# A change to a kernel

A Trainium2 kernel in raw Bass. Each change is traced through the code before it is run; then its result is given, and at the end why.

## The inputs

From the reference program:

~~~python
kernel_name = 'mk_metaformer_d4_conv_nchw512_r4_a529e8'
~~~

The reference program's inputs, by name, type and shape:

~~~text
x: float32 [4, 128, 16, 16]
L0_conv_w_top: float32 [16, 128, 1, 1]
L0_conv_b_top: float32 [16]
L0_conv_w_center: float32 [16, 128, 1, 1]
L0_conv_b_center: float32 [16]
L0_conv_w_bottom: float32 [128, 128, 3, 3]
L0_conv_b_bottom: float32 [128]
L0_conv_w_out: float32 [128, 128, 3, 3]
L0_conv_b_out: float32 [128]
L0_ffn_gate_w: float32 [1, 128, 8]
L0_ffn_experts: float32 [8, 128, 128]
L1_conv_K_w: float32 [49, 128]
L1_conv_K_b: float32 [49]
L1_conv_conv0_w: float32 [128, 128]
L1_conv_conv0_b: float32 [128]
L1_conv_ln_w: float32 [128, 7, 7]
L1_conv_ln_b: float32 [128, 7, 7]
L1_conv_conv1_w: float32 [128, 128]
L1_conv_conv1_b: float32 [128]
L1_ffn_Wg: float32 [128, 8]
L1_ffn_W1: float32 [8, 128, 512]
L1_ffn_W2: float32 [8, 512, 128]
L2_conv_w_offset: float32 [3, 1, 3]
L2_conv_w_deform: float32 [1, 1, 3]
L2_conv_b_deform: float32 [1]
L2_ffn_Wg: float32 [128, 8]
L2_ffn_W1: float32 [8, 128, 512]
L2_ffn_b1: float32 [8, 512]
L2_ffn_W2: float32 [8, 512, 128]
L2_ffn_b2: float32 [8, 128]
L3_conv_conv_w: float32 [128, 1, 1, 1]
L3_conv_scale: float32 [1]
L3_conv_wf: float32 [1]
L3_ffn_w1: float32 [8, 128, 256]
L3_ffn_b1: float32 [8, 256]
L3_ffn_w2: float32 [8, 256, 128]
L3_ffn_b2: float32 [8, 128]
L3_ffn_wg: float32 [128, 8]
L3_ffn_bg: float32 [8]
~~~

## The kernel

This version passes the check below. Parts that the changes do not touch are left out, as marked.

~~~python
from contextlib import ExitStack
import numpy as np
import concourse.bass as bass
from concourse import mybir
F32 = mybir.dt.float32
F32R = mybir.dt.float32r
BF16 = mybir.dt.bfloat16
ALU = mybir.AluOpType
ACT = mybir.ActivationFunctionType
AX = mybir.AxisListType
C = 128
B = 4
SIDE = 16
PIX = SIDE * SIDE
N = B * PIX
HALF = N // 2
# ... lines 17 to 19 left out
E = 8
# ... lines 21 to 28 left out
FREQ = (GRID * GRID - 1) // 2
QF = -(-(1 + 3 * FREQ) // C)
PARAM = {}
for _name, _cols in [
    ("b_bottom", 1), ("b_out", 1), ("b_top", 1), ("b_center", 1), ("w_top", PAB), ("w_center", PAB),
    ("gate_w", E), ("K_w", KK), ("K_b", 1), ("conv0_w", C), ("conv0_b", 1), ("ln_w", KK), ("ln_b", KK),
    ("conv1_w", C), ("conv1_b", C), ("Wg1", E), ("w_offset", 9), ("w_deform", 3), ("b_deform", 1),
    ("Wg2", E), ("L2_b1", E * 4), ("L2_b2", E), ("conv_w", C), ("scale", 1), ("wf", 1),
    ("wg3", E), ("bg3", E), ("L3_b1", E * 2), ("L3_b2", E),
]:
    PARAM[_name] = (sum(c for _, c in PARAM.values()), _cols)
PARAM_COLS = sum(c for _, c in PARAM.values())
CONST = {}
for _name, _cols in [("center", C), ("mean", C), ("eps6", 1), ("eps5", 1), ("ident", C), ("ones", C),
                     ("minus_i", 1), ("shift", 3 * C), ("base", 3 * C)]:
    CONST[_name] = (sum(c for _, c in CONST.values()), _cols)
NORM_CONSTS = CONST["ident"][0]
CONST_COLS = sum(c for _, c in CONST.values())
BLOCKS = 6
UNITS = BLOCKS * E
WIDE = 4 * E
MOE = [
    dict(layer=1, ln=3, q=4, act="Silu", router="Wg1", b1=None, b2=None),
    dict(layer=2, ln=5, q=4, act="Gelu", router="Wg2", b1="L2_b1", b2="L2_b2"),
    dict(layer=3, ln=7, q=2, act="Relu", router="wg3", b1="L3_b1", b2="L3_b2"),
]
START_CLOCK = 7
LAST_COLUMNS = (slice(0, HALF // 2), slice(HALF // 2, HALF))
SLOTS = 4
EARLY = 4
LN_EPS = ["eps6", "eps5"] * 4
SIGNALS = [
# ... lines 61 to 67 stand in the diff
    "bottom_done", "bottom_biased", "bottom_turned", "bottom_ready", "mixed", "mix_added", "mix_hi", "mix_lo",
    "out_conv_done", "x1_ready",
    "gates_done", "expert_out", "expert_kept", "sink_in", "sink_sum", "plan_turned", "plan_ready",
    "gate_ready", "gated", "gated_sum", "pool_gated", "pool_sum",
    "picked", "picked_turned", "combined", "combined_turned", "x2_ready",
    "keys_done", "key_max", "key_exp", "key_diag", "key_turned", "key_ready", "img_turned", "img_ready_act", "img_ready_dve",
    "filt_done", "filt_in", "filt0_done", "stat_in", "stat_sum", "filt_rstd_ln", "filt_rstd", "filt_act", "filt1_done", "filt1_ready",
    "img_freq", "img_freq_kept", "filt_freq", "freq_mult", "img_back", "x3_ready",
    "pooled_in", "offset_done", "pos_ready", "dist_done", "hat_ready", "deform_done", "deform_exp", "x5_ready",
    "alpha_in", "one_added", "sal_done", "sal_rectified", "sal_ready", "sal_sig", "x7_ready",
    "logits_done", "exp_in", "exp_out", "routed", "route_turned", "rows_ready",
    "w_split", "hidden_sums", "hidden", "hidden_hi_act", "hidden_lo", "part_sums", "scaled",
    "state_added", "last_sums", "last_scaled", "last_added",
]
def metaformer(nc, dram, out):
    ctx = ExitStack()
    with ctx:
        def sb(name, shape, dt=F32, scope=ctx):
            return scope.enter_context(nc.sbuf_tensor(name, shape, dt))
        s = {name: ctx.enter_context(nc.semaphore(name)) for name in SIGNALS}
        x = sb("x", [C, N])
        xn = sb("xn", [C, N])
        xh = sb("xh", [C, N], F32R)
        xl = sb("xl", [C, N], F32R)
        sq = sb("sq", [C, N])
        rstd = sb("rstd", [C, N])
        par = sb("par", [C, PARAM_COLS])
        cst = sb("cst", [C, CONST_COLS])
        quiet = sb("quiet", [C, 512], BF16)
        wa = sb("wa", [C, E, 1024])
        dft_x = sb("dft_x", [C, 2, QF * C])
        dft_k = sb("dft_k", [KK, QF * C])
# ... lines 100 to 119 left out
            wb = sb("wb", [C, E, 1024], scope=scope)
        picked = bot[0:E, :]
        with ExitStack() as scope:
            img_t = sb("img_t", [C, TT, C], scope=scope)
            key_d = sb("key_d", [KK, B, KK], scope=scope)
            keye = sb("keye", [KK, N], scope=scope)
            key_t = sb("key_t", [C, TT, KK], scope=scope)
            filt = sb("filt", [C, 4, B, KK], scope=scope)
            filt_t = sb("filt_t", [KK, B * C], scope=scope)
            img_f = sb("img_f", [C, QF, B * C], scope=scope)
            prod_f = sb("prod_f", [C, QF, B * C], scope=scope)
        with ExitStack() as scope:
            hidh = sb("hidh", [C, 2, 4, 512], F32R, scope)
            hidl = sb("hidl", [C, 2, 4, 512], F32R, scope)
            rows = sb("rows", [E, N], scope=scope)
            scores_all = sb("scores_all", [C, SLOTS, HALF], scope=scope)
            parts = sb("parts", [C, 2, HALF], scope=scope)
            pos = sb("pos", [C, 6, C], scope=scope)
            hat = sb("hat", [C, 6, C], scope=scope)
            spread = sb("spread", [C, 2, C], scope=scope)
            wh_all = sb("wh_all", [C, E, 1024], F32R, scope)
            wl_all = sb("wl_all", [C, E, 1024], F32R, scope)
        fm = sq[:, 0:HALF]
        at = [0]
        def piece(cols, rows=C):
            at[0] += cols
            assert at[0] <= 1024
            return small[0:rows, at[0] - cols:at[0]]
        mx, mx4, mxd, nmx, es, rs = piece(4), piece(1, B), piece(4, B), piece(4), piece(4), piece(4)
        plan, r8, r8b, top8 = piece(64), piece(8), piece(8), piece(8, E)
        pick_w, cnt = piece(64), piece(8)
        kmx, kbias, kes, krs = [piece(4, KK) for _ in range(4)]
# ... lines 152 to 158 stand in the diff
            return par[0:rows, at0:at0 + cols]
        def k(name, rows=C):
            at0, cols = CONST[name]
            return cst[0:rows, at0:at0 + cols]
        ident = k("ident")
        def half(t, h):
            return t[:, h * HALF:(h + 1) * HALF]
        def bank(n, rows=C, cols=512, first=0):
            return ps[0:rows, n, first:first + cols]
        def f32(t):
            return t.bitcast(F32)
        def tiles(t):
            return t.rearrange("p (t e) -> p t e", e=E)
        def over(t, n):
            return t.unsqueeze(2).to_broadcast([t.shape[0], t.shape[1], n])
        def again(t, n):
            return t.unsqueeze(1).to_broadcast([t.shape[0], n, t.shape[1]])
        def inside(t, b):
# ... lines 177 to 182 stand in the diff
            return 2 + h if n < 3 else 5 if (n, h) == (3, 1) else 7
        def work(t, n, h):
            return half(t, h) if n < 4 else t[:, 0:HALF]
        def x_ready(eng, version, h):
            if version == 0:
                eng.wait_ge(s[f"x{h}_loaded"], 16)
            elif version in (4, 6, 8):
                eng.wait_ge(s["state_added"], E * (version - 3 + h))
            else:
                eng.wait_ge(s[f"x{version}_ready"], h + 1)
        def wait_count(eng, name, value):
            if not isinstance(value, int) or value > 0:
                eng.wait_ge(s[name], value)
        def chunks(n):
            return 4 * min(n, WIDE) + 2 * max(n - WIDE, 0)
        def widths(n):
            return 4 if n < WIDE else 2
        def sums_bank(n, f):
            return f if n < WIDE else n % 2 * 2 + f
        def sums_free(n, f):
            if n <= WIDE:
                return chunks(n - 1) + f + 1 if n else 0
            return chunks(n - 2) + (2 if n == WIDE + 1 else 0) + f + 1
        def ends_half(n):
            return n % E == E - 1 and n < 4 * E
        def part_bank(n):
            return 4 + n % 2 if n < 5 * E else (4, 5, 7, 6)[n % 4]
        block = ctx.enter_context(nc.Block())
        @block.sync
        def _(sp):
            def spread_scores(k):
                m, h = divmod(k, 2)
                sp.wait_ge(s["rows_ready"], k + 1)
                sp.dma_start(dram["rows"][m][:, h * HALF:(h + 1) * HALF], half(rows, h)).then_inc(s["rows_stored"], 16)
                sp.wait_ge(s["rows_stored"], 16 * (k + 1))
                for n in range(k * E, (k + 1) * E):
# ... lines 219 to 224 left out
                    sp.dma_start(scores_all[:, slot, :], dram["rows"][m, e:e + 1, h * HALF:(h + 1) * HALF]
                                 .to_broadcast([C, HALF])).then_inc(s[f"scores{slot}_in"], 16)
            sp.dma_start(cst[:, 0:NORM_CONSTS], dram["consts"][:, 0:NORM_CONSTS]).then_inc(s["norm_consts_loaded"], 16)
            for h in range(2):
                sp.dma_start(half(x, h).rearrange("p (b n) -> p b n", b=2),
                             dram["x"][2 * h:2 * h + 2].rearrange("b c n -> c b n")).then_inc(s[f"x{h}_loaded"], 16)
            sp.dma_start(par[:], dram["params"]).then_inc(s["params_loaded"], 16)
            sp.dma_start(w33[:, 0], dram["w_bottom"]).then_inc(s["wb_loaded"], 16)
            sp.dma_start(cst[:, NORM_CONSTS:], dram["consts"][:, NORM_CONSTS:]).then_inc(s["consts_loaded"], 16)
            sp.dma_start(w33[:, 1], dram["w_out"]).then_inc(s["wo_loaded"], 16)
            sp.dma_start(we[:], dram["w_experts"]).then_inc(s["we_loaded"], 16)
            sp.dma_start(wa[:], dram["moe1"]).then_inc(s["moe1_loaded"], 16)
            sp.dma_start(dft_x[:], dram["dft_x"]).then_inc(s["dft_loaded"], 16)
            sp.dma_start(dft_k[:], dram["dft_k"]).then_inc(s["dft_loaded"], 16)
            sp.dma_start(dft_o[:], dram["dft_o"]).then_inc(s["dft_loaded"], 16)
            spread_scores(0)
            spread_scores(1)
            spread_scores(2)
            sp.wait_ge(s["w_split"], 2 * E)
            sp.dma_start(wa[:, :, 0:512], dram["moe3"]).then_inc(s["moe3_loaded"], 16)
            spread_scores(3)
            spread_scores(4)
            spread_scores(5)
            x_ready(sp, 8, 0)
            sp.dma_start(out[0:2].rearrange("b c n -> c b n"),
                         half(x, 0).rearrange("p (b n) -> p b n", b=2)).then_inc(s["stored"], 16)
            sp.wait_ge(s["last_added"], 1)
            sp.dma_start(out[2:3].rearrange("b c n -> c b n"), x[:, 2 * PIX:3 * PIX].unsqueeze(1)).then_inc(s["stored"], 16)
            x_ready(sp, 8, 1)
            sp.dma_start(out[3:4].rearrange("b c n -> c b n"), x[:, 3 * PIX:4 * PIX].unsqueeze(1)).then_inc(s["stored"], 16)
            sp.wait_ge(s["stored"], 48)
# ... lines 256 to 261 stand in the diff
                pool.tensor_copy(hi, src).then_inc(s["pool_step"], 1)
                pool.wait_ge(s["pool_step"], n)
                pool.tensor_tensor(lo, src, f32(hi), ALU.subtract).then_inc(done, 1)
            pool.wait_ge(s["wb_loaded"], 16)
            split(w33h[:, 0], w33l[:, 0], w33[:, 0], s["wb_split"], 1)
            pool.wait_ge(s["wo_loaded"], 16)
            split(w33h[:, 1], w33l[:, 1], w33[:, 1], s["wo_split"], 2)
            pool.wait_ge(s["we_loaded"], 16)
            split(weh[:], wel[:], we[:], s["we_split"], 3)
            gated = wb[:, POOL_T:TT]
            pool.wait_ge(s["expert_kept"], 2 * TT)
            pool.wait_ge(s["gate_ready"], 1)
            for t in range(POOL_T, TT):
                tile = wb[:, t, :].rearrange("p (e c) -> p e c", c=C)
                pool.tensor_tensor(tile, tile, over(gate[:, t * E:(t + 1) * E], C), ALU.mult).then_inc(s["pool_gated"], 1)
            pool.wait_ge(s["pool_gated"], TT - POOL_T)
            for i, w in enumerate((4 * C, 2 * C)):
                pool.tensor_tensor(gated[:, :, 0:w], gated[:, :, 0:w], gated[:, :, w:2 * w], ALU.add).then_inc(s["pool_sum"], 1)
                pool.wait_ge(s["pool_sum"], i + 1)
            pool.tensor_tensor(sq.rearrange("p (t c) -> p t c", c=C)[:, POOL_T:TT, :], gated[:, :, 0:C],
                               gated[:, :, C:2 * C], ALU.add).then_inc(s["pool_sum"], 1)
            def split_expert(e, w):
                pool.tensor_copy(wh_all[:, e, 0:w], wa[:, e, 0:w])
                pool.drain()
                for first in range(0, w, 512):
                    cols = slice(first, first + 512)
                    last = pool.tensor_tensor(wl_all[:, e, cols], wa[:, e, cols], f32(wh_all[:, e, cols]), ALU.subtract)
                last.then_inc(s["w_split"], 1)
            def add_part(n):
                h = n // E % 2
                if ends_half(n):
                    pool.wait_ge(s["state_added"], n + 1)
                    return
# ... lines 295 to 300 stand in the diff
                split_expert(e, 1024)
            pool.wait_ge(s["norm_lo"], 6)
            for n in range(E):
                for e in range(EARLY + 2 * n, min(EARLY + 2 * n + 2, E)):
                    split_expert(e, 1024)
                add_part(n)
# ... lines 307 to 318 stand in the diff
                add_part(n)
        @block.tensor
        def _(pe):
            def mm3(o, wh, wl, xhi, xlo, start=True, stop=True):
                pe.matmul(o, wh, xhi, start=start, stop=False)
                pe.matmul(o, wl, xhi, start=False, stop=False)
                return pe.matmul(o, wh, xlo, start=False, stop=stop)
            def center(n, h):
                x_ready(pe, n, h)
                pe.matmul(bank(center_bank(n, h)), k("center"), half(x, h), start=True, stop=True).then_inc(s["centered"], 1)
            def variance(n, h):
                pe.wait_ge(s["squared"], seq(n, h))
                pe.matmul(bank(variance_bank(n, h)), k("mean"), work(sq, n, h), start=True, stop=True).then_inc(s["variance"], 1)
            def norm(n, halves=(0, 1)):
                for h in halves:
                    center(n, h)
                for h in halves:
                    variance(n, h)
            def keep_clock(n, b):
                for _ in range(n):
                    pe.matmul(bank(b), quiet[:, 0:C], quiet[:], start=True, stop=True)
            pe.wait_ge(s["quiet_zero"], 1)
            keep_clock(START_CLOCK, 7)
            pe.wait_ge(s["norm_consts_loaded"], 16)
            norm(0)
            pe.wait_ge(s["params_loaded"], 16)
            for h in range(2):
                pe.wait_ge(s["normed"], h + 1)
                window = xp[:, 2 * h:2 * h + 2, 1:1 + SIDE, 1:1 + SIDE]
                for w, b0 in (("w_top", 0), ("w_center", 2)):
                    pe.matmul(bank(b0 + h, PAB), p(w), window, start=True, stop=True).then_inc(s["proj_done"], 1)
# ... lines 350 to 399 left out
            conv33(0, xph, xpl, s["norm_hi"], s["norm_lo"], 0, s["bottom_done"],
                   between={**{(0, 4 + b): lambda b=b: scores(b) for b in range(B)}, (1, 0): turn_max, (1, 1): spread_max,
                            (1, 3): lambda: turn_bottom(0), (1, 5): lambda: sum_exp(0), (1, 6): lambda: mix(0)})
            def gates(h):
                pe.wait_ge(s["normed"], 3 + h)
# ... lines 405 to 410 left out
            conv33(1, xph, xpl, s["mix_hi"], s["mix_lo"], 0, s["out_conv_done"],
                   between={(0, 2): lambda: turn_bottom(1), (0, 3): lambda: sum_exp(1), (0, 4): lambda: mix(1),
                            (1, 2): lambda: center(1, 0), (1, 4): lambda: variance(1, 0)})
# ... lines 414 to 416 left out
            pe.wait_ge(s["norm_hi"], 4)
            pe.wait_ge(s["norm_lo"], 4)
# ... lines 419 to 458 left out
            for h in range(2):
                pe.wait_ge(s["normed"], 5 + h)
# ... lines 461 to 523 left out
            def logits(kb):
                m, h = divmod(kb, 2)
                pe.wait_ge(s["normed"], seq(MOE[m]["ln"], h))
                if kb == 1:
                    pe.wait_ge(s["exp_in"], 1)
                for t in range(4):
                    last = pe.matmul(bank(7, cols=E, first=t * E), half(xn, h)[:, t * C:(t + 1) * C], p(MOE[m]["router"]),
                                     start=True, stop=True)
                last.then_inc(s["logits_done"], 1)
            def turn_route(kb):
                h = kb % 2
                pe.wait_ge(s["routed"], kb + 1)
                if kb == 1:
                    pe.wait_ge(s["rows_ready"], 1)
                for t in range(4):
                    last = pe.transpose(bank(6 if kb < 2 else 7, E, C, t * C), wgt[:, (4 * h + t) * E:(4 * h + t + 1) * E], ident)
                last.then_inc(s["route_turned"], 1)
            def front(n, chunks_of=None):
# ... lines 542 to 544 left out
                for f in range(q_n) if chunks_of is None else chunks_of:
                    if f == 0:
                        if e == 0:
                            pe.wait_ge(s["norm_hi"], 4 + kb + 1)
                            pe.wait_ge(s["norm_lo"], 4 + kb + 1)
# ... lines 550 to 554 left out
            def part_free(n):
                if n == 0:
                    pe.wait_ge(s["normed"], seq(3, 1))
# ... lines 558 to 607 left out
            def offsets(h):
                pe.wait_ge(s["pooled_in"], h + 1)
                pe.wait_ge(s["normed"], seq(4, h))
# ... lines 611 to 629 left out
            logits(0)
            front(0)
            logits(1)
            for n in range(E):
                first_half(n)
                second_half(n)
                if n == 0:
                    turn_route(0)
                elif n == 3:
                    turn_route(1)
            for kb in (1, 2):
                nx = kb + 1
                hh = nx % 2
                for j in range(E):
                    first_half(kb * E + j)
                    if j == 0:
                        center(4, hh)
                    elif j == 4:
                        variance(5, hh)
                    elif j == 5:
                        logits(nx)
                    elif j == 7:
                        turn_route(nx)
                    second_half(kb * E + j)
                    if j == 0:
                        if kb >= 2:
                            pe.wait_ge(s["rows_ready"], kb + 1)
                        variance(4, hh)
                    elif j == 1:
                        offsets(hh)
                    elif j == 2:
                        deform(hh)
                    elif j == 3:
                        center(5, hh)
            for j in range(E):
                first_half(3 * E + j)
# ... lines 666 to 684 stand in the diff
                    pe.wait_ge(s["rows_ready"], 5)
                    variance(6, 1)
                elif j == 4:
                    variance(7, 1)
                elif j == 5:
                    logits(5)
                elif j == 7:
                    turn_route(5)
                second_half(4 * E + j)
                if j == 0:
                    center(6, 1)
                elif j == 2:
                    saliency(1)
                elif j == 3:
                    center(7, 1)
            for j in range(E - 1):
                first_half(5 * E + j)
                second_half(5 * E + j)
            last_back()
        @block.scalar
        def _(act):
            def square(n, h):
                act.wait_ge(s["centered"], seq(n, h))
                act.activation(work(sq, n, h), bank(center_bank(n, h)), ACT.Square).then_inc(s["squared"], 1)
# ... lines 709 to 716 stand in the diff
            def norm(n, split=None):
                if n == 0:
                    act.wait_ge(s["norm_consts_loaded"], 16)
                    act.preload_act_table_set("natural_log_exp_and_others")
                if n == 1:
                    for h in range(2):
                        square(n, h)
                        inverse_root(n, h)
                        high_part(n, h)
                else:
                    for h in range(2):
                        square(n, h)
                    for h in range(2):
                        inverse_root(n, h)
            norm(0)
            for h in range(2):
                act.wait_ge(s["normed"], h + 1)
                act.activation(xph[:, 2 * h:2 * h + 2].rearrange("p b y x -> p (b y x)"),
                               xp[:, 2 * h:2 * h + 2].rearrange("p b y x -> p (b y x)"), ACT.Copy).then_inc(s["norm_hi"], 1)
            for h in range(2):
                act.wait_ge(s["proj_done"], 2 * h + 1)
                act.activation(half(top, h), bank(h, PAB), ACT.Identity, bias=p("b_top", PAB)).then_inc(s["top_ready"], 1)
            def bottom_bias(h):
                act.wait_ge(s["bottom_done"], h + 1)
                act.activation(half(bot, h), bank(4 + h), ACT.Identity, bias=p("b_bottom")).then_inc(s["bottom_biased"], 1)
            bottom_bias(0)
            for b in range(B):
                act.wait_ge(s["neg_max"], 1)
                act.activation(expo[:, b].rearrange("p j n -> p (j n)"), bank(b), ACT.Exp, bias=nmx[:, b:b + 1],
                               accum_out=es[:, b:b + 1]).then_inc(s["exp_done"], 1)
            def mix_high(h):
# ... lines 748 to 766 left out
            for b in range(B):
                if b % 2 == 0:
                    act.wait_ge(s["key_max"], b // 2 + 1)
                act.activation(keye[:, b * PIX:(b + 1) * PIX], bank(4 + b // 2, KK, PIX, b % 2 * PIX), ACT.Exp,
                               bias=kbias[:, b:b + 1], accum_out=kes[:, b:b + 1]).then_inc(s["key_exp"], 1)
# ... lines 772 to 774 left out
            for q in range(QF):
                act.wait_ge(s["img_freq"], q + 1)
                act.activation(img_f[:, q, :], bank(q % 4), ACT.Copy).then_inc(s["img_freq_kept"], 1)
                if q == 2:
                    act.wait_ge(s["stat_sum"], 2)
                    act.activation(st, bank(7, cols=B, first=B), ACT.Ln, bias=k("eps5"), scale=1.0 / (C * KK)).then_inc(s["filt_rstd_ln"], 1)
                    act.wait_ge(s["filt_rstd_ln"], 1)
                    act.activation(st, st, ACT.Exp, scale=-0.5).then_inc(s["filt_rstd"], 1)
            def hidden(n, f):
# ... lines 784 to 786 left out
                bias = p(spec["b1"])[:, e * q_n + f:e * q_n + f + 1] if spec["b1"] else 0.0
# ... lines 788 to 791 left out
                act.activation(hidh[:, n % 2, f, :], sums, func, bias=bias).then_inc(s["hidden_hi_act"], 1)
                act.activation(sums, sums, func, bias=bias).then_inc(s["hidden"], 1)
            def route_exp(kb):
                h = kb % 2
                act.wait_ge(s["exp_in"], kb + 1)
                act.activation(ew[:, 32 * h:32 * h + 32], lg2[:, 32 * h:32 * h + 32], ACT.Exp).then_inc(s["exp_out"], 1)
            def route_tanh(kb):
                h = kb % 2
                act.wait_ge(s["exp_in"], kb + 1)
                act.activation(ew[:, 32 * h:32 * h + 32], lg2[:, 32 * h:32 * h + 32], ACT.Tanh, scale=0.5).then_inc(s["exp_out"], 1)
            def hats(h, b):
                act.wait_ge(s["pos_ready"], 2 * h + b + 1)
                seg = pos[:, 3 * b:3 * b + 3, :].rearrange("p a c -> p (a c)")
                act.activation(seg, seg, ACT.Abs, bias=k("minus_i")).then_inc(s["dist_done"], 1)
                act.wait_ge(s["dist_done"], 2 * h + b + 1)
                act.activation(hat[:, 3 * b:3 * b + 3, :].rearrange("p a c -> p (a c)"), seg, ACT.Relu,
                               bias=1.0, scale=-1.0).then_inc(s["hat_ready"], 1)
            def gate_tanh(h):
                act.wait_ge(s["deform_done"], h + 1)
                act.activation(gate4[:, 2 * h:2 * h + 2], bank(6, cols=2), ACT.Tanh, bias=half_b,
                               scale=0.5).then_inc(s["deform_exp"], 1)
            def rectify(h):
                act.wait_ge(s["sal_done"], h + 1)
                act.activation(fm, bank(7), ACT.Relu).then_inc(s["sal_rectified"], 1)
            def saliency_tanh(h):
                act.wait_ge(s["sal_ready"], h + 1)
                act.activation(fm, fm, ACT.Tanh, scale=half_scale).then_inc(s["sal_sig"], 1)
            norm(3)
            for h in range(2):
                high_part(3, h)
            act.preload_act_table_set("silu_and_others")
            for n in range(E + 1):
                for f in range(4):
                    hidden(n, f)
# ... lines 826 to 853 stand in the diff
            for j in range(1, E):
                for f in range(4):
# ... lines 856 to 874 stand in the diff
            for j in range(0, E + 1):
                for f in range(2):
                    hidden(4 * E + j, f)
                    if (j, f) == (1, 1):
                        square(6, 1)
                    elif (j, f) == (2, 0):
                        inverse_root(6, 1)
                    elif (j, f) == (2, 1):
                        act.preload_act_table_set("exp_and_others")
                    elif (j, f) == (3, 0):
                        rectify(1)
                    elif (j, f) == (3, 1):
                        saliency_tanh(1)
                    elif (j, f) == (4, 1):
                        square(7, 1)
                    elif (j, f) == (5, 0):
                        act.preload_act_table_set("natural_log_exp_and_others")
                        inverse_root(7, 1)
                    elif (j, f) == (5, 1):
                        high_part(7, 1)
                    elif (j, f) == (6, 1):
                        route_exp(5)
            for n in range(5 * E + 1, UNITS):
                for f in range(2):
                    hidden(n, f)
        @block.vector
        def _(dve):
            steps = [0]
            def step(ins):
                steps[0] += 1
                ins.then_inc(s["dve_step"], 1)
                dve.wait_ge(s["dve_step"], steps[0])
            def norm(n):
# ... lines 908 to 914 stand in the diff
                    dve.tensor_tensor(xp[:, 2 * h:2 * h + 2, 1:1 + SIDE, 1:1 + SIDE],
                                      centered.rearrange("p (b y x) -> p b y x", b=2, y=SIDE),
                                      half(rstd, h).rearrange("p (b y x) -> p b y x", b=2, y=SIDE),
                                      ALU.mult).then_inc(s["normed"], 1)
                else:
                    dve.tensor_tensor(half(xn, h), centered, work(rstd, n, h), ALU.mult).then_inc(s["normed"], 1)
            def norm_low(n, h, count):
                dve.wait_ge(s["norm_hi"], count)
                dve.wait_ge(s["normed"], seq(n, h))
                dve.tensor_tensor(half(xl, h), half(xn, h), f32(half(xh, h)), ALU.subtract).then_inc(s["norm_lo"], 1)
            norm(0)
            for h in range(2):
                dve.wait_ge(s["norm_hi"], h + 1)
                dve.wait_ge(s["normed"], h + 1)
                seg = [t[:, 2 * h:2 * h + 2].rearrange("p b y x -> p (b y x)") for t in (xpl, xp, xph)]
                dve.tensor_tensor(seg[0], seg[1], f32(seg[2]), ALU.subtract).then_inc(s["norm_lo"], 1)
            dve.wait_ge(s["params_loaded"], 16)
            for h in range(2):
                dve.wait_ge(s["proj_done"], 2 * h + 2)
                dve.tensor_scalar(half(cen, h), bank(2 + h, PAB), p("b_center", PAB), None, ALU.add).then_inc(s["center_ready"], 1)
            shifts = k("shift").rearrange("p (d i) -> p d i", d=3)
            woff = p("w_offset")
            def shift_weights(j):
                step(dve.tensor_scalar(shiftw[:, j, :], shifts[:, 0, :], woff[:, 3 * j:3 * j + 1], None, ALU.mult))
                for d in range(1, 3):
                    step(dve.scalar_tensor_tensor(shiftw[:, j, :], shifts[:, d, :], woff[:, 3 * j + d:3 * j + d + 1],
                                                  shiftw[:, j, :], ALU.mult, ALU.add))
            dve.wait_ge(s["consts_loaded"], 16)
            for b in range(B):
                dve.wait_ge(s["scores_done"], b + 1)
                dve.tensor_reduce(mx[:, b:b + 1], bank(b), AX.X, ALU.max).then_inc(s["score_max"], 1)
# ... lines 946 to 970 left out
            step(dve.tensor_scalar(half_wf, p("wf"), -0.5, None, ALU.mult))
            step(dve.tensor_scalar(rest_wf, p("wf"), -0.5, 1.0, ALU.mult, ALU.add))
            step(dve.tensor_scalar(half_scale, p("scale"), 0.5, None, ALU.mult))
            step(dve.memset(pair, -BIG))
            step(dve.tensor_scalar(half_b, p("b_deform"), 0.5, None, ALU.mult))
# ... lines 976 to 1159 left out
            def pool_sums(n, h):
                dve.wait_ge(s["normed"], seq(n, h))
# ... lines 1162 to 1186 left out
            def add_rest(h):
                dve.tensor_scalar(half(x, h), half(x, h), rest_wf, None, ALU.add).then_inc(s["one_added"], 1)
# ... lines 1189 to 1191 left out
            def saliency_half(h):
                dve.wait_ge(s["sal_sig"], h + 1)
                dve.wait_ge(s["one_added"], h + 1)
                dve.scalar_tensor_tensor(half(x, h), fm, half_wf, half(x, h), ALU.mult, ALU.add).then_inc(s["x7_ready"], 1)
# ... lines 1196 to 1215 left out
            route_start(0)
            route_pick(0)
            for f in range(4):
                low(0, f)
                if f == 1:
                    route_end(0)
            for f in range(4):
                low(1, f)
                if f == 0:
                    route_start(1)
            keep_rows(0)
            route_pick(1)
            for f in range(4):
                low(2, f)
                if f == 1:
                    route_end(1)
            scale(0)
            scale(1)
            for n in range(3, E + 1):
                for f in range(4):
                    if f == 3:
                        scale(n - 1)
                    low(n, f)
                if n == 5:
                    keep_rows(1)
            for kb in (1, 2):
                nx = kb + 1
                hh = nx % 2
                for j in range(1, E + 1):
                    n = kb * E + j
                    for f in range(4):
# ... lines 1247 to 1279 stand in the diff
            for j in range(1, E + 1):
                n = 3 * E + j
                for f in range(widths(n)):
# ... lines 1283 to 1313 stand in the diff
                for f in range(2):
                    if (j, f) == (2, 1):
                        norm_half(6, 1)
                        pool_sums(6, 1)
                        saliency_inputs(1)
                    if f == 1:
                        scale(n - 1)
                    if (j, f) == (3, 1):
                        threshold(1)
                        add_rest(1)
                    elif (j, f) == (6, 1):
                        norm_low(7, 1, 4 + 6)
                    low(n, f)
                    if (j, f) == (3, 1):
                        saliency_half(1)
                    elif (j, f) == (5, 1):
                        norm_half(7, 1)
                    elif (j, f) == (6, 1):
                        route_start(5)
                        route_pick(5)
                    elif (j, f) == (7, 0):
                        route_end(5)
                    elif (j, f) == (8, 0):
                        keep_rows(5)
            low(5 * E + 1, 0)
            low(5 * E + 1, 1)
            for n in range(5 * E + 2, UNITS):
                for f in range(2):
                    low(n, f)
                scale(n - 2)
            scale(UNITS - 2)
            finish(UNITS - 1)
def constants():
    cols = {
        "center": np.eye(C) - 1.0 / C, "mean": np.full((C, C), 1.0 / C), "ident": np.eye(C), "ones": np.ones((C, C)),
# ... lines 1349 to 1414 left out
def kernel(**inputs):
# ... lines 1416 to 1424 left out
    dram["rows"] = nc.dram_tensor("rows_scratch", (len(MOE), E, N), F32, kind="Internal").ap()
# ... lines 1426 to 1429 left out
~~~

## The check

Each version is built for the chip and then run in the instruction-level simulator with its race detector on. The run must end, and the outputs must be finite and agree with the reference within bounds. A version can fail by a data race, a semaphore race, a deadlock, NaN or inf, wrong values, a read of memory that it has not written, or a refusal by the build. The simulator fills memory that was never written with NaN and refuses most reads of bytes that still belong to an earlier tile.

## Change 1, to the kernel above

~~~diff
--- before.py
+++ after.py
@@ -61,7 +61,7 @@
     "x0_loaded", "x1_loaded", "params_loaded", "norm_consts_loaded", "consts_loaded", "wb_loaded", "wo_loaded", "we_loaded", "dft_loaded", "rows_stored", "scores0_in", "scores1_in", "scores2_in", "scores3_in",
     "moe1_loaded", "moe2_loaded", "moe3_loaded", "stored",
     "borders_zero", "quiet_zero", "wb_split", "wo_split", "we_split", "pool_step",
-    "centered", "squared", "variance", "log_var", "rstd", "normed", "norm_hi", "norm_lo",
+    "centered", "squared", "variance", "log_var", "exponent", "var_kept", "root_taken", "rstd", "normed", "norm_hi", "norm_lo",
     "dve_step",
     "proj_done", "top_ready", "center_ready", "scores_done", "score_max", "max_turned", "max_diag", "max_spread",
     "neg_max", "exp_done", "exp_summed", "exp_recip",
@@ -152,7 +152,7 @@
         st = piece(4)
         pool4, wpool, gate4 = piece(4), piece(12), piece(4)
         lg, lg2, ew, oh1, oh2, wgt, rem, tops, pair, m8 = [piece(64) for _ in range(9)] + [piece(8)]
-        half_wf, rest_wf, half_b, half_scale = [piece(1) for _ in range(4)]
+        half_wf, rest_wf, half_b, half_scale, minus_half = [piece(1) for _ in range(5)]
         gate, share = oh1, oh2
         def p(name, rows=C):
             at0, cols = PARAM[name]
@@ -177,6 +177,8 @@
             return t[:, b, 1:1 + SIDE, 1:1 + SIDE]
         def seq(n, h):
             return 2 * n + h + 1 if n < 4 else 4 * (n // 2) + 2 * h + n % 2 + 1
+        def pool_roots(n, h):
+            return 4 * (n // 2 - 2) + 2 * h + n % 2 + 1
         def center_bank(n, h):
             return h if n < 3 else 4 if (n, h) == (3, 1) else 6
         def variance_bank(n, h):
@@ -256,6 +258,7 @@
         @block.gpsimd
         def _(pool):
             pool.memset(quiet[:], 0.0).then_inc(s["quiet_zero"], 1)
+            pool.memset(minus_half[:], -0.5).then_inc(s["exponent"], 1)
             pool.memset(xp[:], 0.0).then_inc(s["borders_zero"], 1)
             pool.memset(yp[:], 0.0).then_inc(s["borders_zero"], 1)
             def split(hi, lo, src, done, n):
@@ -295,6 +298,11 @@
                 wait_count(pool, "state_added", n)
                 pool.wait_ge(s["scaled"], n + 1)
                 pool.tensor_tensor(half(x, h), half(x, h), parts[:, n % 2, :], ALU.add).then_inc(s["state_added"], 1)
+            def inverse_root(n, h):
+                pool.wait_ge(s["exponent"], 1)
+                pool.wait_ge(s["var_kept"], pool_roots(n, h))
+                r = work(rstd, n, h)
+                pool.tensor_tensor(r, r, minus_half[:, 0:1].to_broadcast([C, HALF]), ALU.pow).then_inc(s["root_taken"], 1)
             pool.wait_ge(s["filt_act"], 1)
             pool.wait_ge(s["moe1_loaded"], 16)
             for e in range(EARLY):
@@ -307,12 +315,24 @@
             pool.wait_ge(s["moe2_loaded"], 16)
             for n in range(E, 2 * E):
                 add_part(n)
+                if n % E == 0:
+                    inverse_root(4, 0)
                 pool.wait_ge(s["part_sums"], n + 1)
                 split_expert(n % E, 1024)
+                if n % E == 3:
+                    inverse_root(5, 0)
             for n in range(2 * E, 3 * E):
                 add_part(n)
+                if n % E == 0:
+                    inverse_root(4, 1)
+                elif n % E == 3:
+                    inverse_root(5, 1)
             for n in range(3 * E, 4 * E):
                 add_part(n)
+                if n % E == 0:
+                    inverse_root(6, 0)
+                elif n % E == 3:
+                    inverse_root(7, 0)
                 pool.wait_ge(s["moe3_loaded"], 16)
                 split_expert(n % E, 512)
             for n in range(4 * E, UNITS - 1):
@@ -666,19 +686,19 @@
                 if j == 0:
                     center(6, 0)
                 elif j == 3:
-                    variance(7, 0)
-                elif j == 4:
-                    logits(4)
-                elif j == 6:
-                    turn_route(4)
+                    center(7, 0)
                 second_half(3 * E + j)
                 if j == 0:
                     pe.wait_ge(s["rows_ready"], 4)
                     variance(6, 0)
                 elif j == 1:
                     saliency(0)
-                elif j == 2:
-                    center(7, 0)
+                elif j == 3:
+                    variance(7, 0)
+                elif j == 4:
+                    logits(4)
+                elif j == 6:
+                    turn_route(4)
             for j in range(E):
                 first_half(4 * E + j)
                 if j == 1:
@@ -709,8 +729,12 @@
             def inverse_root(n, h):
                 act.wait_ge(s["variance"], seq(n, h))
                 act.activation(work(rstd, n, h), bank(variance_bank(n, h)), ACT.Ln, bias=k(LN_EPS[n])).then_inc(s["log_var"], 1)
-                act.wait_ge(s["log_var"], seq(n, h))
+                act.wait_ge(s["log_var"], seq(n, h) if n < 4 else seq(n, h) - pool_roots(7, 0))
                 act.activation(work(rstd, n, h), work(rstd, n, h), ACT.Exp, scale=-0.5).then_inc(s["rstd"], 1)
+            def keep_variance(n, h):
+                act.wait_ge(s["variance"], seq(n, h))
+                act.wait_ge(s["normed"], seq(n, h) - 1)
+                act.activation(work(rstd, n, h), bank(variance_bank(n, h)), ACT.Identity, bias=k(LN_EPS[n])).then_inc(s["var_kept"], 1)
             def high_part(n, h):
                 act.wait_ge(s["normed"], seq(n, h))
                 act.activation(half(xh, h), half(xn, h), ACT.Copy).then_inc(s["norm_hi"], 1)
@@ -826,28 +850,27 @@
                     if n < 2 and f == 1:
                         route_tanh(n)
             for kb in (1, 2):
-                own = "silu_and_others" if kb == 1 else "gelu_and_others"
                 hh = (kb + 1) % 2
                 for j in range(1, E + 1):
                     for f in range(4):
                         hidden(kb * E + j, f)
                         if (j, f) == (1, 1):
                             square(4, hh)
-                        elif (j, f) in ((1, 3), (5, 1)):
-                            act.preload_act_table_set("natural_log_exp_and_others")
-                            inverse_root(4 if j == 1 else 5, hh)
-                            act.preload_act_table_set(own)
-                        elif (j, f) == (2, 3):
+                        elif (j, f) == (2, 0):
+                            keep_variance(4, hh)
+                        elif (j, f) == (3, 1):
                             hats(hh, 0)
-                        elif (j, f) == (3, 0):
+                        elif (j, f) == (3, 2):
                             hats(hh, 1)
-                        elif (j, f) == (3, 1):
+                        elif (j, f) == (4, 0):
                             gate_tanh(hh)
-                        elif (j, f) == (4, 3):
+                        elif (j, f) == (5, 0):
                             square(5, hh)
                         elif (j, f) == (5, 2):
+                            keep_variance(5, hh)
+                        elif (j, f) == (6, 0):
                             high_part(5, hh)
-                        elif (j, f) == (6, 1):
+                        elif (j, f) == (7, 0):
                             route_tanh(kb + 1)
                         elif (j, f) == (7, 3) and kb == 1:
                             act.preload_act_table_set("gelu_and_others")
@@ -856,19 +879,19 @@
                     hidden(3 * E + j, f)
                     if (j, f) == (1, 1):
                         square(6, 0)
-                    elif (j, f) in ((1, 3), (4, 1)):
-                        act.preload_act_table_set("natural_log_exp_and_others")
-                        inverse_root(6 if j == 1 else 7, 0)
-                        act.preload_act_table_set("gelu_and_others")
-                    elif (j, f) == (2, 1):
+                    elif (j, f) == (2, 0):
+                        keep_variance(6, 0)
+                    elif (j, f) == (3, 0):
                         rectify(0)
-                    elif (j, f) == (2, 2):
+                    elif (j, f) == (3, 2):
                         saliency_tanh(0)
-                    elif (j, f) == (3, 3):
+                    elif (j, f) == (4, 2):
                         square(7, 0)
-                    elif (j, f) == (4, 2):
+                    elif (j, f) == (5, 0):
+                        keep_variance(7, 0)
+                    elif (j, f) == (5, 2):
                         high_part(7, 0)
-                    elif (j, f) == (5, 1):
+                    elif (j, f) == (6, 2):
                         route_tanh(4)
                     elif (j, f) == (7, 3):
                         act.preload_act_table_set("natural_log_exp_and_others")
@@ -908,7 +931,12 @@
                 for h in range(2):
                     norm_half(n, h)
             def norm_half(n, h):
-                dve.wait_ge(s["rstd"], seq(n, h))
+                if n < 4:
+                    dve.wait_ge(s["rstd"], seq(n, h))
+                elif (n, h) in ((6, 1), (7, 1)):
+                    dve.wait_ge(s["rstd"], seq(n, h) - pool_roots(7, 0))
+                else:
+                    dve.wait_ge(s["root_taken"], pool_roots(n, h))
                 centered = bank(center_bank(n, h))
                 if n == 0:
                     dve.wait_ge(s["borders_zero"], 1)
@@ -1247,33 +1275,32 @@
                         if f == 3:
                             scale(n - 1)
                         low(n, f)
-                        if (j, f) == (1, 3):
+                        if (j, f) == (2, 1):
                             norm_half(4, hh)
                             pool_sums(4, hh)
                             offset_inputs(hh)
-                        elif (j, f) == (2, 0):
+                        elif (j, f) == (2, 2):
                             deform_inputs(hh)
-                        elif (j, f) == (2, 1):
+                        elif (j, f) == (2, 3):
                             positions(hh, 0)
-                        elif (j, f) == (2, 2):
+                        elif (j, f) == (3, 0):
                             positions(hh, 1)
-                        elif (j, f) == (3, 1):
+                        elif (j, f) == (4, 0):
                             gate_half(hh)
-                        elif (j, f) == (5, 1):
+                        elif (j, f) == (5, 3):
                             norm_half(5, hh)
-                        elif (j, f) == (5, 2):
+                        elif (j, f) == (6, 1):
                             norm_low(5, hh, 4 + nx + 1)
-                        elif (j, f) == (5, 3):
+                        elif (j, f) == (6, 2):
                             route_start(nx)
-                        elif (j, f) == (6, 0):
+                        elif (j, f) == (6, 3):
                             route_pick(nx)
-                        elif (j, f) == (6, 2):
+                        elif (j, f) == (7, 1):
                             route_exps(nx)
-                        elif (j, f) == (6, 3):
+                        elif (j, f) == (7, 2):
                             route_softmax(nx)
-                        elif (j, f) == (7, 0):
                             route_two(nx)
-                        elif (j, f) == (7, 1):
+                        elif (j, f) == (7, 3):
                             route_shares(nx)
                         elif (j, f) == (8, 1):
                             keep_rows(nx)
@@ -1283,31 +1310,31 @@
                     if f == widths(n) - 1:
                         scale(n - 1)
                     low(n, f)
-                    if (j, f) == (1, 3):
+                    if (j, f) == (2, 1):
                         norm_half(6, 0)
                         pool_sums(6, 0)
                         saliency_inputs(0)
-                    elif (j, f) == (2, 0):
+                    elif (j, f) == (2, 3):
                         add_rest(0)
-                    elif (j, f) == (2, 1):
+                    elif (j, f) == (3, 1):
                         threshold(0)
-                    elif (j, f) == (2, 2):
+                    elif (j, f) == (3, 3):
                         saliency_half(0)
-                    elif (j, f) == (4, 1):
+                    elif (j, f) == (5, 1):
                         norm_half(7, 0)
-                    elif (j, f) == (4, 2):
+                    elif (j, f) == (5, 3):
                         norm_low(7, 0, 4 + 5)
-                    elif (j, f) == (4, 3):
+                    elif (j, f) == (6, 0):
                         route_start(4)
-                    elif (j, f) == (5, 0):
+                    elif (j, f) == (6, 1):
                         route_pick(4)
-                    elif (j, f) == (5, 2):
+                    elif (j, f) == (6, 3):
                         route_exps(4)
-                    elif (j, f) == (5, 3):
+                    elif (j, f) == (7, 0):
                         route_two(4)
-                    elif (j, f) == (6, 0):
+                    elif (j, f) == (7, 1):
                         route_shares(4)
-                    elif (j, f) == (7, 1):
+                    elif (j, f) == (7, 3):
                         keep_rows(4)
             for j in range(1, E + 1):
                 n = 4 * E + j
~~~

### Trace

1. Hunks in order.
- SIGNALS gains `exponent`, `var_kept`, `root_taken`.
- `small` gains one column, `minus_half`.
- `pool_roots` is added.
- Pool gets a memset of `minus_half`, an `inverse_root` (in-place pow on `rstd`), and six calls between `add_part` calls.
- PE, in the n=24..31 loop: `center(7,0)` goes mid-unit at j=3. `variance(7,0)`, `logits(4)` and `turn_route(4)` go after `second_half`.
- ACT: the `log_var` wait is renumbered, `keep_variance` is added (bank 7 to `rstd`), the Ln/Exp pairs and table switches go, and calls move later.
- DVE: `norm_half` waits on a new semaphore for six cases, and calls move later.

2. Numbers. `seq` for (4,0),(5,0),(4,1),(5,1),(6,0),(7,0),(6,1),(7,1) is 9..16; `pool_roots` gives 1..6 for the first six. `pool_roots(7,0)` = 6. ACT still runs `inverse_root` for n<4 (8 increments), then for (6,1) and (7,1). Its waits are 15-6=9 and 16-6=10, and `norm_half` uses the same 9 and 10 on `rstd`. ACT, Pool and DVE all visit the six cases in the same order, so the counts agree.

3. Space. The printed pieces are 21+88+72+16+4+20+584+4 = 809 columns, and the new one makes 810, against `assert at[0] <= 1024`. The list stays under the 256 semaphores on the core, of which some are reserved.

4. Is `minus_half` written before it is read? `pool.memset(minus_half[:], -0.5)` increments `exponent`, and `pool.wait_ge(s["exponent"], 1)` precedes each pow. The pow touches only SBUF, which Pool can reach; each core reads its own partitions. The input is variance plus eps, so positive. The Trainium skill does not say whether Pool's tensor_tensor takes pow; nothing printed forbids it, so this stays a residual risk.

5. `rstd[:, 0:HALF]` hazards. ACT writes after `act.wait_ge(s["normed"], seq(n, h) - 1)`, so the previous DVE reader is done; for (4,0) that is 8, all of norm 3. Pool waits `var_kept`; DVE waits `root_taken`. What about ACT's direct write at (6,1)? It has no `normed` wait. It waits `variance` 15, from PE after `logits(4)`, which waits `normed` 14. The chain holds through PE's in-order queue.

6. Bank 7. `variance(4,h)` is followed by `offsets`, which waits `normed` for norm 4; that follows `root_taken` and hence `var_kept`. `logits(nx)` waits `normed` of norm 5. `saliency(0)` output is read by `rectify` before `x7_ready`, which `center(7,0)` and so `variance(7,0)` follow. `logits(4)` waits `normed` 14. So no new overlap appears. In bank 6, `center(5,h)` waits `x5_ready`, behind `deform_exp`.

7. Deadlock, kb=1, norm 4. The final loop stops at `first_half(46)` and then `last_back()`, so unit n's two halves must issue the front of n+1. PE issues `variance(4,0)` after `second_half(8)`; `square` comes after `hidden(9,1)`, whose front is already out. ACT's `keep_variance` follows `hidden(10,0)`, front issued by `second_half(9)`. PE then sits in `offsets` until DVE passes `low(10,1)`; ACT can supply that. Pool reaches the root after `add_part(8)`, which needs `scaled` 9, given by `scale(8)` at n=9, f=3. This closes.

8. Norm 5, kb=1. `deform` sits after `second_half(10)` and needs `hats` after `hidden(11,2)` and `positions` after `low(11,0)`: front(11) is out. `center(5,0)` sits after `second_half(11)` and needs `gate_half` after `low(12,0)`: front(12) is out.

9. `variance(5,0)` sits between `first_half(12)` and `second_half(12)`, while `square(5, hh)` now follows `hidden(13,0)`. Does `first_half(12)` already issue chunk 0 of front(13)? Those lines are left out. `front(n, chunks_of=None)` takes a chunk subset, and the sums bank frees per chunk (`sums_free`), consistent with the front being split over the two halves, chunk 0 first. If it were issued only in the second half, PE and ACT would hang. The printed lines do not show that.

10. Pool stalls before norm 5. It stops after `add_part(11)` and `split_expert(3)` for `var_kept` 2, after `hidden(13,2)`. DVE before `norm_half(5,0)` needs only up to `scale(12)`, whose `parts` slot 0 was freed by `add_part(10)`. `scale(13)` and `scale(14)` come later. No cycle. kb=2 is the same with n+8: stop after `add_part(19)`, last needed `scale(20)`, slot freed by `add_part(18)`.

11. n=24..31. `center(7,0)` mid-27 needs `saliency_half` after `low(27,3)`, front(27) issued by `second_half(26)`. `square` after `hidden(28,2)`: `variance(7,0)` is after `second_half(27)`. `keep_variance` follows `hidden(29,0)`, and DVE norms after `low(29,1)`, while `logits(4)` is after `second_half(28)`. `turn_route(4)` after `second_half(30)` needs `route_shares` at n=31. Every needed front is issued. Pool at n=27 finishes `add_part(27)` and then waits for `hidden(29,0)`; DVE needs `scale(27)` before, and its slot was freed by `add_part(25)`. `keep_rows(4)` at n=31 precedes the `rows_ready` 5 wait.

12. Later users. `high_part(5)` after `hidden(14,0)`, `norm_low` after `low(14,1)`, and front(16) needs both only later. `route_tanh(2)` at n=15, f=0 follows `route_pick` at n=14; `turn_route(2)` mid-15 needs `route_shares` after `low(15,3)`. `add_rest(0)` touches half 0 while Pool adds into half 1 for n=24..30.

13. Tables. Removing the switches leaves silu, then gelu, active; the added Identity needs no anchor. `Square`, `Copy`, `Abs`, `Relu` and `Tanh` were already run under those sets. Loads for (6,1) at (7,3) remain.

14. Weighing. Counters, buffers and banks close; the riskiest access is Pool's in-place write of `rstd`, closed by `pool.wait_ge(s["var_kept"], pool_roots(n, h))` and the `root_taken` wait. The open risks are the unseen split of front (a hang) and pow on Pool (a refusal). A pass is forecast.

Verdict before the run: it passes the check (chance of passing: 79 in 100).

### Result

The version passed the check. It also gave the right result on a Trainium2 chip.

## Why change 1 passed

A near version failed with a data race:

~~~text
RaceCondition: Single-core race (core 0)
WRITE(rstd) without proper synchronization with prior op WRITE(rstd) which is Pool instruction #96, but this WRITE is only synchronized with Pool instructions through #94.
Prior Instruction I-372 :  PL TensorTensor wait:S[var_kept]>=3 out=[dt.float32@rstd_set:[[1024, 128], [1, 512]]] in=[dt.float32@rstd_set:[[1024, 128], [1, 512]], dt.float32@small_set+809:[[1024, 128], [0, 512]]] op=AluOpType.pow  update:S[root_taken]++1
[cut]
~~~

From that version to this one:

~~~diff
--- before.py
+++ after.py
@@ -179,5 +179,5 @@
             return 2 * n + h + 1 if n < 4 else 4 * (n // 2) + 2 * h + n % 2 + 1
         def pool_roots(n, h):
-            return 2 * (n // 2 - 2) + 2 * h + n % 2 + 1
+            return 4 * (n // 2 - 2) + 2 * h + n % 2 + 1
         def center_bank(n, h):
             return h if n < 3 else 4 if (n, h) == (3, 1) else 6
~~~

The break point is the numbering of Pool's six roots. `return 4 * (n // 2 - 2) + 2 * h + n % 2 + 1` gives (4,0), (5,0), (4,1), (5,1), (6,0), (7,0) the values 1 to 6, one per increment of `var_kept` and `root_taken`. Each pow therefore waits for its own variance, and each `norm_half` for its own pow. Each next `keep_variance` waits on `normed`, so it follows that DVE read and hence the pow; the Ln for (6,1) has no such wait and follows them through PE, as step 5 says.

With the near version's factor 2 the values are 1, 2, 3, 4, 3, 4. (6,0) shares 3 with (4,1), so its pow and its `norm_half` wait for counts already passed. The message's pow with `var_kept]>=3` is likely the (6,0) one, because the (4,1) pow is truly waited for by its own `norm_half`. The racing write is not named: likely `keep_variance` for (6,0), or for (7,0). Neither waits for that pow.

The same factor would also make `seq(n, h) - pool_roots(7, 0)` 11 for (6,1), where only 9 `log_var` increments exist by then: likely a hang, not run.

The deciding rule, that a count must be reachable only by the increment meant, comes from the code; the race comes from the message.

The trace in hindsight. Steps 2 and 5 decided it: the six values 1 to 6, the corrected waits 9 and 10, and the chain `normed`, `root_taken`, `var_kept`. The 809 older columns of step 3 recount correctly, and the message's `small_set+809` agrees.

Steps 6 to 12 rest in part on left-out bodies such as `first_half`, `scale` and `low`; step 9 says so, and its chunk-order reading was a guess. The pass settles that the build accepts pow on Pool (step 4) and that the run does not hang at `variance(5,0)` (step 9). The chip run gave the right result too.

To carry over. When a change moves some uses of a shared counter to a new semaphore with computed thresholds, list every threshold in issue order: where each wait is meant for its own increment, as here, the thresholds must be distinct and each equal the number of increments made up to the one meant, and any offset subtracted from the old counter must match the number of uses moved.
